# A change to a kernel

A Trainium2 kernel in raw Bass. Each change is traced through the code before it is run; then its result is given, and at the end why.

## The inputs

From the reference program:

~~~python
kernel_name = 'mk_hybrid_d1_jaxref_r8_f5af06'
~~~

The reference program's inputs, by name, type and shape:

~~~text
L0_attn_a_x: float32 [8, 512, 128]
L0_attn_a_norm_w: float32 [128]
L0_attn_a_Wq: float32 [128, 128]
L0_attn_a_Wk: float32 [128, 128]
L0_attn_a_Wv: float32 [128, 128]
L0_attn_a_Wqf: float32 [8, 16]
L0_attn_a_Wkf: float32 [8, 16]
L0_attn_a_Wout: float32 [256, 128]
L0_attn_b_xk: float32 [4, 128, 128]
L0_attn_b_xv: float32 [4, 128, 128]
L0_attn_b_time_decay: float32 [128, 1]
L0_attn_b_time_first: float32 [128, 1]
L0_attn_b_time_mix_k: float32 [1, 1, 128]
L0_attn_b_time_mix_v: float32 [1, 1, 128]
L0_attn_b_time_mix_r: float32 [1, 1, 128]
L0_attn_b_Wk: float32 [128, 128]
L0_attn_b_Wv: float32 [128, 128]
L0_attn_b_Wr: float32 [128, 128]
L0_attn_b_Wo: float32 [128, 128]
L0_ffn_router_w: float32 [128, 8]
L0_ffn_router_b: float32 [8]
L0_ffn_w1: float32 [8, 128, 1024]
L0_ffn_w2: float32 [8, 512, 128]
~~~

## The kernel

This version passes the check below. Parts that the changes do not touch are left out, as marked.

~~~python
import concourse.bass as bass
from concourse import mybir
from contextlib import ExitStack
F32 = mybir.dt.float32
BF16 = mybir.dt.bfloat16
I32 = mybir.dt.int32
U32 = mybir.dt.uint32
ALU = mybir.AluOpType
ACT = mybir.ActivationFunctionType
AX = mybir.AxisListType
P = 128
B = 8
T = 512
TPB = T // P
NT = B * TPB
H = 16
HD = P // H
FEAT = 16
WIN = 64
NW = T // WIN
NP = H // 2
PARTS = 3
ROWS = 6 * HD
HALF = 64
NEG = -1.0e30
E = 8
FFN = 512
KF = FFN // P
ROW = 2 * P + 1
SLOTS = NT + E - 1
EPS_LN = 1e-5
EPS_RMS = 1e-6
EPS_LIN = 1e-6
EPS_RWKV = 1e-8
K_CLAMP = 60.0
PRODUCTS = [(0, 0), (0, 1), (0, 2), (1, 0), (1, 1), (2, 0)]
class Chain:
    def __init__(self, engine, sem):
        self.engine, self.sem, self.base, self.n = engine, sem, 0, 0
    def at(self, base):
        self.base, self.n = base, 0
    def link(self, ins):
        self.n += 1
        ins.then_inc(self.sem, 1)
        self.engine.wait_ge(self.sem, self.base + self.n)
LN = 4
LNT = NT // LN
assert LNT >= 2 * TPB
def part_stats(nc, ch, x, stats, mv, q):
    for t in range(LNT * q, LNT * q + LNT):
        st = nc.vector.bn_stats(stats[:, t, :], x[:, t, :])
    ch.link(st)
    for t in range(LNT * q, LNT * q + LNT):
        last = nc.vector.bn_aggr(mv[:, t, :], stats[:, t, :])
    return last
def build(nc, x_in, norm_w, Wq, Wk, Wv, Wqf, Wkf, Wout, xk_in, xv_in, time_decay, time_first,
          mix_k, mix_v, mix_r, Wk_b, Wv_b, Wr_b, Wo_b, router_w, router_b, w1, w2, out):
    x_tiles = x_in.rearrange("b (t p) d -> p (b t) d", p=P)
    xn_dram = {name: nc.dram_tensor(f"{name}_xn_dram", (NT * P, ROW), F32).ap() for name in ("ffn1", "ffn2")}
    x2_dram = nc.dram_tensor("x2_dram", ((NT + SLOTS) * P, P), F32).ap()
    out_rows = out.rearrange("b t d -> (b t) d")
    with ExitStack() as ctx:
        def sb(name, shape, dt=F32):
            return ctx.enter_context(nc.sbuf_tensor(name, shape, dt))
        X = sb("X", [P, NT, P])
# ... lines 66 to 88 left out
LOADED = 16 * 2
SPLIT = 16 * 18
def plan():
    LIN_UNITS, UNITS = 12, 16
# ... lines 93 to 97 left out
    def extra(kind, b, n):
        jobs.append((kind, b, n, 0, side[0]))
        side[0] = 9 - side[0]
    for b in range(B):
        behind, after, ahead = b > 0, b + 1 < B, b + 2 < B
        for n in range(UNITS):
            jobs += [("unit", b, n, 0, 0), ("unit", b, n, 1, 2)]
            late = 0 if behind else 1
            if n == 0 and behind:
                extra("negmax", b, 0)
            if n == late and ahead:
                extra("turn", b + 2, 0)
            if n in (1, 3) and behind:
                for half in range(2):
                    extra("norm", b - 1, n - 1 + half)
            if n == 2 + late and ahead:
                extra("proj", b + 2, 0)
                extra("proj", b + 2, 1)
            if n == 4 + late:
                if ahead:
                    extra("proj", b + 2, 2)
                if after:
                    extra("v", b + 1, 0)
            if n == 5 and behind:
                extra("back", b - 1, 0)
                extra("back", b - 1, 1)
            if n == 7 and behind:
                extra("out", b - 1, 0)
            if b == 0 and 2 <= n < 8:
                jobs += [("max", 0, m, 0, 4) for m in ((n - 2,) if n < 6 else (2 * n - 8, 2 * n - 7))]
            if b == 0 and n == 8:
                extra("negmax", 0, 0)
            if n >= 8 and after:
                jobs.append(("max", b + 1, n - 8, 0, 4))
    for kind, count in (("norm", 4), ("back", 2), ("out", 1)):
        for n in range(count):
            extra(kind, B - 1, n)
    return jobs
def build_attention(nc, x_tiles, norm_w, Wq, Wk, Wv, Wqf, Wkf, Wout, X, ident, identb, mv, rstd, stats, half):
    LIN = [[(0, 0)], [(1, 0)], [(2, 0), (3, 2 * P)]]
    NL = 4 * len(LIN)
    NU = NL + 4
    RP = 4
    LAG = 3
    SUM = 16
    AWAKE = 64
    GROUPS = [(0, 4), (4, 8), (8, 16), (16, 24), (24, 32)]
    group_of = [next(g for g, (lo, hi) in enumerate(GROUPS) if b * TPB < hi) for b in range(B)]
    jobs = plan()
    parts_dram = nc.dram_tensor("parts_dram", (3, B, len(PRODUCTS), P, T), BF16).ap()
    negmax_dram = nc.dram_tensor("negmax_dram", (B, NP * NW, PARTS * P), BF16).ap()
    with ExitStack() as ctx:
        def sb(name, shape, dt=F32):
            return ctx.enter_context(nc.sbuf_tensor(name, shape, dt))
        def sem(name):
            return ctx.enter_context(nc.semaphore(name))
        def both(name):
            return [sem(name + "_even"), sem(name + "_odd")]
        sc = ctx.enter_context(nc.psum_tensor("scores", [P, 6, T], F32))
        acc = ctx.enter_context(nc.psum_tensor("acc", [P, 2, T], F32))
        qs = [sb(f"qs{u}", [P, NP, T], BF16) for u in range(2)]
        ks = [sb(f"ks{u}", [P, WIN + NP * T], BF16) for u in range(2)]
        k2s = [sb(f"k2s{u}", [P, NP, T], BF16) for u in range(2)]
        maskq = sb("maskq", [P, NW, P], BF16)
        limit = sb("limit", [P, NW, WIN])
        vpad = [sb(f"vpad{u}", [P, NW, H, 32]) for u in range(2)]
        prob = sb("prob", [P, RP, 2, 1024])
        parts = sb("parts", [P, 2, 3, PARTS, T], BF16)
        rem = sb("rem", [P, 3, T])
        hn = sb("hn", [P, 2, TPB, P])
        hT = sb("hT", [P, 2, WIN + T])
        mx = sb("mx", [P, 2, 2, NP, NW // 2])
        nm = sb("nm", [NP * NW, 2, PARTS, P], BF16)
        nr = sb("nr", [NP * NW, P])
        sums_sb = sb("sums_sb", [P, 2, 2, T])
        den, rden = sb("den", [P, 2, TPB * H // 2]), sb("rden", [P, 2, TPB * H // 2])
        ytok = sb("ytok", [P, 2, TPB, P])
        yT = sb("yT", [P, 2, T])
        wo = sb("wo", [P, 2, P])
        wq, wk, wv = sb("wq", [P, P]), sb("wk", [P, P]), sb("wv", [P, P])
        nw = sb("nw", [P, 1])
        wqfT, wkfT = sb("wqfT", [FEAT, HD]), sb("wkfT", [FEAT, HD])
        qrep, krep = sb("qrep", [FEAT, HD, H]), sb("krep", [FEAT, HD, H])
        wqp, wkp = sb("wqp", [P, P]), sb("wkp", [P, P])
        wkpT, wk2 = sb("wkpT", [P, P]), sb("wk2", [P, P])
        same = sb("same", [P, H])
        feat = sb("feat", [P, P])
        r2, t1, hs = sb("r2", [P, NT]), sb("t1", [P, NT]), sb("hs", [P, NT])
        gain, shift = sb("gain", [P, NT]), sb("shift", [P, NT])
        x_in_s, w_in_s, wo_s = [sem(f"x_loaded{g}") for g in range(len(GROUPS))], sem("w_loaded"), sem("wout_loaded")
        const_s, pads_s, vpad_s, maskq_s = sem("consts"), sem("pads_ready"), both("vpad_zeroed"), sem("maskq_ready")
        pch, vch = sem("pool_steps"), sem("dve_steps")
        stat_s, scale_s, resid_s = sem("stats_done"), sem("scales_done"), sem("residual_ready")
        weights_s, feat_s, wkpT_s, wk2_s = sem("weights_ready_q"), sem("feat_done"), sem("wkpT_ready"), sem("wk2_ready")
        feat_ps, wkpT_ps, wk2_ps = sem("feat_psum"), sem("wkpT_psum"), sem("wk2_psum")
        hn_s, hnT_s, hT_s = sem("hn_ready"), sem("hnT_psum"), sem("hT_ready")
        proj_s, v_s = sem("proj_psum"), sem("v_psum")
        part1_s, rest_s, parts_s = sem("first_part"), sem("rest_ready"), sem("parts_ready")
        vready, vmoved = sem("v_spread"), sem("v_moved")
        stored, q_loaded, k_loaded, k2_loaded = (both(n) for n in ("parts_stored", "q_loaded", "k_loaded", "k2_loaded"))
        nm_stored, nm_loaded = both("negmax_stored"), both("negmax_loaded")
        masked_s = sem("lin_masked")
        limit_s, limited = sem("limit_ready"), sem("local_weights_limited")
        mjob, tjob, ujob, njob, bjob, ojob = (sem(n) for n in (
            "max_scores", "negmax_transposed", "unit_scores", "sums_transposed", "y_transposed", "out_ready"))
        maxed, split_s, exped, normed, backed, added = (sem(n) for n in (
            "max_done", "negmax_split", "weights_ready", "normalised", "yT_ready", "out_added"))
        pv_s, copied = sem("unit_summed"), sem("sums_copied")
        pe_go, sp_go = sem("pe_goes"), sem("sp_goes")
        block = ctx.enter_context(nc.Block())
        def wide(bank):
            return sc[:, bank:bank + 2, :].rearrange("p a t -> p (a t)")
        def unit_no(b, n):
            return b * NU + n
        def scores_read(b, n, a):
            return 2 * unit_no(b, n) + a + 1
        def limits(b, n):
            return 2 * ((NU - NL) * b + n - NL) + 2
        def masks(b, n):
            return 2 * (b * NL + n) + 2
        def values(u, odd, s):
            return vpad[u][:].rearrange("p (t o) (h s) r -> p o s t h r", o=2, s=2)[:, odd, s, :, :, SUM * s:SUM * s + HD]
        @block.sync
        def _(sp):
            def load_x(g):
                lo, hi = GROUPS[g]
                sp.dma_start(X[:, lo:hi, :], x_tiles[:, lo:hi, :]).then_inc(x_in_s[g], 16)
            def store(b, n, part):
                u = b % 2
                for m, (kp, qp) in enumerate(PRODUCTS):
                    if (qp if n == 0 else kp) == part:
                        sp.dma_start(parts_dram[n, b, m], parts[:, u, n, part]).then_inc(stored[u], 16)
            def store_all(b):
                for n in range(2):
                    sp.wait_ge(part1_s, 3 * b + n + 1)
                    store(b, n, 0)
                    sp.wait_ge(parts_s, 3 * b + n + 1)
                    for part in range(1, PARTS):
                        store(b, n, part)
                sp.wait_ge(part1_s, 3 * b + 3)
                store(b, 2, 0)
                sp.wait_ge(parts_s, 3 * b + 3)
                for part in range(1, PARTS):
                    store(b, 2, part)
            def load(b, n, dst, loaded):
                src = parts_dram[n, b].rearrange("m (d x h) t -> x (m d) (h t)", x=2, h=NP)
                for hh in range(2):
                    rows = slice(hh * HALF, hh * HALF + ROWS)
                    sp.dma_start(dst(rows), src[hh]).then_inc(loaded[b % 2], 16)
                    if b >= 2:
                        sp.wait_ge(loaded[b % 2], LOADED * (b // 2) + 16 * hh + 16)
            def load_q(b):
                u = b % 2
                load(b, 0, lambda rows: qs[u][rows, :, :].rearrange("r h t -> r (h t)"), q_loaded)
            def load_k(b):
                u = b % 2
                load(b, 1, lambda rows: ks[u][rows, WIN:], k_loaded)
            def load_k2(b):
                u = b % 2
                load(b, 2, lambda rows: k2s[u][rows, :, :].rearrange("r h t -> r (h t)"), k2_loaded)
            def negmax(b):
                u = b % 2
                sp.wait_ge(split_s, b + 1)
                sp.dma_start(negmax_dram[b], nm[:, u].rearrange("k c q -> k (c q)")).then_inc(nm_stored[u], 16)
                sp.wait_ge(nm_stored[u], 16 * (b // 2 + 1))
                rows = negmax_dram[b].rearrange("(h k) (c f q) -> h f c k q", h=2, f=2, q=WIN)
                for hh in range(2):
                    lo = HALF * hh + ROWS
                    for f in range(2):
                        sp.dma_start(qs[u][lo:lo + PARTS, :, :].rearrange("c m (w f q) -> c f (m w) q", f=2, q=WIN)[:, f],
                                     rows[hh, f]).then_inc(nm_loaded[u], 16)
            load_x(0)
# ... lines 270 to 297 left out
            for b in range(B):
                negmax(b)
                if b + 2 < B:
                    store_all(b + 2)
                    sp.wait_ge(stored[b % 2], SPLIT * (b // 2 + 2))
                    sp.wait_ge(exped, scores_read(b, NL - 1, 1))
                    load_k2(b + 2)
                    sp.wait_ge(exped, scores_read(b, NU - 1, 1))
                    load_q(b + 2)
                    load_k(b + 2)
        @block.gpsimd
        def _(pool):
            ch = Chain(pool, pch)
            def scales(g):
                part = slice(*GROUPS[g])
                pool.wait_ge(stat_s, g + 1)
                ch.link(nc.gpsimd.tensor_scalar(t1[:, part], mv[:, part, 1], EPS_LN, None, ALU.add))
                ch.link(nc.gpsimd.tensor_tensor(rstd[:, part], t1[:, part], half[:, part], ALU.pow))
                ch.link(nc.gpsimd.tensor_tensor(t1[:, part], rstd[:, part], rstd[:, part], ALU.mult))
                ch.link(nc.gpsimd.tensor_tensor(t1[:, part], t1[:, part], mv[:, part, 1], ALU.mult))
                ch.link(nc.gpsimd.tensor_scalar(t1[:, part], t1[:, part], EPS_RMS, None, ALU.add))
                ch.link(nc.gpsimd.tensor_tensor(r2[:, part], t1[:, part], half[:, part], ALU.pow))
                nc.gpsimd.tensor_tensor(hs[:, part], rstd[:, part], r2[:, part], ALU.mult).then_inc(scale_s, 1)
            nc.gpsimd.memset(half[:], -0.5)
            ch.link(nc.gpsimd.memset(same[:], 0.0))
            ch.link(nc.gpsimd.memset(ident[:], 0.0))
            nc.gpsimd.affine_select(out=ident[:], in_=ident[:], compare_op=ALU.not_equal, fill=1.0,
                                    base=0, pattern=[[-1, P]], channel_multiplier=1)
            for d in range(HD):
                ch.link(nc.gpsimd.affine_select(out=same[:], in_=same[:], compare_op=ALU.not_equal, fill=0.5,
                                                base=-H * d, pattern=[[-1, H]], channel_multiplier=1))
            ch.link(nc.gpsimd.tensor_copy(identb[:], ident[:]))
            nc.gpsimd.memset(hT[:, :, 0:WIN], 0.0).then_inc(const_s, 1)
            scales(0)
            scales(1)
            scales(2)
            ch.link(nc.gpsimd.memset(maskq[:], 0.0))
            for lo in (0, WIN):
                m = maskq[lo:lo + WIN, :, :]
                ch.link(nc.gpsimd.affine_select(out=m, in_=m, compare_op=ALU.is_ge, fill=NEG, base=0,
                                                pattern=[[0, NW], [1, P]], channel_multiplier=-1))
                ch.link(nc.gpsimd.affine_select(out=m, in_=m, compare_op=ALU.is_ge, fill=NEG, base=WIN,
                                                pattern=[[0, NW], [-1, P]], channel_multiplier=1))
            nc.gpsimd.memset(maskq[:, 0, 0:WIN], NEG).then_inc(maskq_s, 1)
            ch.link(nc.gpsimd.memset(limit[:], 3.0e38))
            ch.link(nc.gpsimd.affine_select(out=limit[0:WIN], in_=limit[0:WIN], compare_op=ALU.is_ge, fill=0.0, base=0,
                                            pattern=[[0, NW], [-1, WIN]], channel_multiplier=1))
            ch.link(nc.gpsimd.affine_select(out=limit[WIN:], in_=limit[WIN:], compare_op=ALU.is_ge, fill=0.0, base=0,
                                            pattern=[[0, NW], [1, WIN]], channel_multiplier=-1))
            nc.gpsimd.memset(limit[0:WIN, 0, :], 0.0).then_inc(limit_s, 1)
            ch.link(nc.gpsimd.memset(vpad[1][:], 0.0))
            for s in range(2):
                nc.gpsimd.memset(vpad[1][:].rearrange("p w (h s) r -> p (w h) s r", s=2)
                                 [:, :, s, SUM * s + HD:SUM * s + HD + 1], 1.0).then_inc(vpad_s[1], 1)
            for kind, b, n, a, slot in jobs:
                if kind == "v":
                    u = b % 2
                    pool.wait_ge(vready, 2 * b + 2)
                    if b:
                        pool.wait_ge(masked_s, masks(b - 1, 5 if b == 1 else 4))
                    else:
                        pool.wait_ge(vpad_s[1], 2)
                    for s in range(2):
                        ch.link(nc.gpsimd.tensor_copy(values(u, 0, s)[WIN:], values(u, 1, s)[0:WIN]))
                        ch.link(nc.gpsimd.tensor_copy(values(u, 0, s)[0:WIN, 1:], values(u, 1, s)[WIN:, 0:TPB - 1]))
                    pool.sem_inc(vmoved, 1)
                if kind == "unit" and n < NL:
                    pool.wait_ge(exped, scores_read(b, n, a))
                    for kc, col in LIN[n % len(LIN)]:
                        m = prob[:, n % RP, a, :].rearrange("p (h n) -> p h n", h=2)[:, :, col:col + P]
                        sel = nc.gpsimd.affine_select(out=m, in_=m, compare_op=ALU.is_ge, fill=0.0, base=0,
                                                      pattern=[[0, 2], [1, P]], channel_multiplier=-1)
                    sel.then_inc(masked_s, 1)
                if (kind, b, a) == ("unit", 0, 1) and n in (4, 7):
                    scales(3 if n == 4 else 4)
                if (kind, b, n, a) == ("unit", 0, 9, 1):
                    ch.link(nc.gpsimd.tensor_scalar(shift[:], mv[:, :, 0], -1.0, None, ALU.mult))
                    ch.link(nc.gpsimd.tensor_tensor(shift[:], shift[:], rstd[:], ALU.mult))
                    ch.link(nc.gpsimd.tensor_scalar(gain[:], rstd[:], 1.0, None, ALU.add))
                if (kind, n, a) == ("unit", NL, 0):
                    pool.wait_ge(hn_s, b + 1)
                    for t in range(b * TPB, b * TPB + TPB):
                        r = nc.gpsimd.tensor_scalar(X[:, t, :], X[:, t, :], gain[:, t:t + 1], shift[:, t:t + 1],
                                                    ALU.mult, ALU.add)
                    r.then_inc(resid_s, 1)
        @block.scalar
        def _(act):
            for kind, b, n, a, slot in jobs:
                u = b % 2
                ps = sc[:, slot, :]
                if kind == "kweight":
                    act.wait_ge(wkpT_ps, 1)
                    nc.scalar.activation(wkpT[:], ps[:, 0:P], ACT.Copy).then_inc(wkpT_s, 1)
                if kind == "k2weight":
                    act.wait_ge(wk2_ps, 1)
                    nc.scalar.activation(wk2[:], ps[:, 0:P], ACT.Copy).then_inc(wk2_s, 1)
                if kind == "turn":
                    act.wait_ge(hnT_s, b + 1)
                    if b == 0:
                        act.wait_ge(const_s, 1)
                    nc.scalar.activation(hT[:, u, WIN:], ps[:, 0:T], ACT.Copy).then_inc(hT_s, 1)
                if kind == "proj":
                    act.wait_ge(proj_s, 3 * b + n + 1)
                    if b >= 2 and n == 0:
                        act.wait_ge(stored[u], SPLIT * (b // 2))
                    nc.scalar.activation(parts[:, u, n, 0, :], ps, ACT.Copy).then_inc(part1_s, 1)
                if kind == "v":
                    act.wait_ge(v_s, b + 1)
                    act.wait_ge(vpad_s[u], 2)
                    if b >= 2:
                        act.wait_ge(pv_s, (b - 1) * NU)
                    for s in range(2):
                        nc.scalar.activation(values(u, 1, s), ps[:, 0:T].rearrange("p (t h s d) -> p s t h d", t=TPB, s=2, d=HD)[:, s],
                                             ACT.Copy).then_inc(vready, 1)
                if kind == "back":
                    act.wait_ge(bjob, 2 * b + n + 1)
                    nc.scalar.activation(yT[:, n, :], ps, ACT.Copy).then_inc(backed, 1)
                if kind == "unit":
                    act.wait_ge(ujob, scores_read(b, n, a))
                    if unit_no(b, n) >= RP:
                        act.wait_ge(pv_s, unit_no(b, n) - RP + 1)
                    if n < NL:
                        w = max(col + (TPB - kc) * P for kc, col in LIN[n % len(LIN)])
                        nc.scalar.activation(prob[:, n % RP, a, :].rearrange("p (h n) -> p h n", h=2)[:, :, 0:w],
                                             sc[:, slot:slot + 2, 0:w],
                                             ACT.Square, bias=1.0).then_inc(exped, 1)
                    else:
                        nc.scalar.activation(prob[:, n % RP, a, :], wide(slot), ACT.Exp, scale=float(HD) ** -0.5)\
                            .then_inc(exped, 1)
        @block.vector
        def _(dve):
            V = nc.vector
            ch = Chain(dve, vch)
            def statistics(g):
                lo, hi = GROUPS[g]
                dve.wait_ge(x_in_s[g], 16)
                for t in range(lo, hi):
                    st = V.bn_stats(stats[:, t, :], X[:, t, :])
                ch.link(st)
                for t in range(lo, hi):
                    last = V.bn_aggr(mv[:, t, :], stats[:, t, :])
                last.then_inc(stat_s, 1)
            def tokens_in(b):
                dve.wait_ge(scale_s, group_of[b] + 1)
                if b >= 2:
                    dve.wait_ge(hnT_s, b - 1)
                for t in range(TPB):
                    k = b * TPB + t
                    h = V.tensor_scalar(hn[:, b % 2, t, :], X[:, k, :], mv[:, k, 0:1], hs[:, k:k + 1], ALU.subtract,
                                        ALU.mult)
                h.then_inc(hn_s, 1)
            def copy_sums(b, c):
                last = (NL // 2 - 1, NL - 1, NL + 1, NU - 1)[c]
                dve.wait_ge(pv_s, unit_no(b, last) + 1)
                V.tensor_copy(sums_sb[:, c // 2, c % 2, :], acc[:, c % 2, :]).then_inc(copied, 1)
            def limit_weights(b, n):
                if (b, n) == (0, NL):
                    dve.wait_ge(limit_s, 1)
                for a in range(2):
                    dve.wait_ge(exped, scores_read(b, n, a))
                    w = prob[:, n % RP, a, :].rearrange("p (h t) -> p h t", h=2)
                    V.tensor_tensor(w, w, limit[:].rearrange("p w q -> p (w q)").unsqueeze(1).broadcast_to([P, 2, T]),
                                    ALU.min).then_inc(limited, 1)
            copy_at = {}
            for b in range(B):
                for c, last in enumerate((NL // 2 - 1, NL - 1, NL + 1, NU - 1)):
                    copy_at[unit_no(b, last) + LAG] = (b, c)
            V.memset(ks[0][:], 1.0).then_inc(pads_s, 1)
            statistics(0)
            dve.wait_ge(w_in_s, 96)
            for dst, w in ((wqp, wq), (wkp, wk)):
                V.tensor_scalar(dst[:].rearrange("p (d h) -> p h d", h=H), w[:].rearrange("p (h d) -> p h d", d=HD),
                                nw[:], None, ALU.mult)
            V.tensor_scalar(wv[:], wv[:], nw[:], None, ALU.mult)
            V.tensor_copy(qrep[:], wqfT[:].unsqueeze(2).broadcast_to([FEAT, HD, H]))
            V.tensor_copy(krep[:], wkfT[:].unsqueeze(2).broadcast_to([FEAT, HD, H])).then_inc(weights_s, 1)
            statistics(1)
            for kind, b, n, a, slot in jobs:
                u = b % 2
                ps = sc[:, slot, :]
                if kind == "feat":
                    dve.wait_ge(const_s, 1)
                    dve.wait_ge(feat_ps, 1)
                    V.tensor_tensor(feat[:].rearrange("p (d h) -> p d h", h=H), ps[:, 0:P].rearrange("p (d h) -> p d h", h=H),
                                    same[:].unsqueeze(1).broadcast_to([P, HD, H]), ALU.mult).then_inc(feat_s, 1)
                    tokens_in(0)
                if kind == "k2weight":
                    tokens_in(1)
                if kind == "proj":
                    dve.wait_ge(part1_s, 3 * b + n + 1)
                    ch.link(V.tensor_tensor(rem[:, n], ps, parts[:, u, n, 0, :], ALU.subtract))
                    V.sem_inc(rest_s, 1)
                    ch.link(V.tensor_copy(parts[:, u, n, 1, :], rem[:, n]))
                    V.tensor_tensor(parts[:, u, n, 2, :], rem[:, n], parts[:, u, n, 1, :], ALU.subtract)\
# ... lines 492 to 503 left out
                if kind == "negmax":
                    dve.wait_ge(tjob, b + 1)
                    tr = ps[0:NP * NW, 0:P]
                    ch.link(V.tensor_copy(nm[:, u, 0, :], tr))
                    ch.link(V.tensor_tensor(nr[:], tr, nm[:, u, 0, :], ALU.subtract))
                    ch.link(V.tensor_copy(nm[:, u, 1, :], nr[:]))
                    V.tensor_tensor(nm[:, u, 2, :], nr[:], nm[:, u, 1, :], ALU.subtract).then_inc(split_s, 1)
                if kind == "norm":
# ... lines 512 to 516 left out
                    V.tensor_tensor(ytok[:, n // 2, half_t * g:half_t * g + half_t].rearrange("p t (h d) -> p (t h) d", d=HD),
                                    s[:, :, 0:HD], rden[:, g].unsqueeze(2).broadcast_to([P, half_t * H, HD]),
                                    ALU.mult).then_inc(normed, 1)
                if kind == "out":
# ... lines 521 to 524 left out
                if kind == "max":
                    dve.wait_ge(mjob, b * NP + n + 1)
                    V.tensor_reduce(mx[:, u, :, n, :], sc[:, slot:slot + 2, :].rearrange("p h (w k) -> p h w k", k=P), AX.X, ALU.max,
                                    negate=True).then_inc(maxed, 1)
                if kind == "unit" and a == 0 and unit_no(b, n) and (n - 1) % NU >= NL:
                    limit_weights(*divmod(unit_no(b, n) - 1, NU))
                if kind == "unit" and a == 1:
                    if unit_no(b, n) in copy_at:
                        copy_sums(*copy_at[unit_no(b, n)])
                    if n == NU - 2 and b + 3 < B:
                        tokens_in(b + 3)
                    if (b, n) == (B - 1, NU - 1):
                        limit_weights(b, n)
                        copy_sums(B - 1, 2)
                        copy_sums(B - 1, 3)
        @block.tensor
        def _(pe):
            free = [None] * 6
            def take(bank, banks, reader, value):
                for used in {free[k] for k in range(bank, bank + banks)} - {None}:
                    pe.wait_ge(*used)
                    pe.sem_inc(pe_go, 1)
                free[bank:bank + banks] = [(reader, value)] * banks
            def half_of(hh):
                return slice(HALF * hh, HALF * hh + HALF)
            def lin_scores(u, j, part, a, slot):
                p = j + 4 * a
                for kc, col in LIN[part]:
                    for hh in range(2):
                        rows = slice(HALF * hh, HALF * hh + ROWS)
                        mm = nc.tensor.matmul(sc[:, slot + hh, col:col + T - P * kc], k2s[u][rows, p, P * kc:P * kc + P],
                                              qs[u][rows, p, P * kc:], start=True, stop=True)
                return mm
            def win_scores(u, j, a, slot):
                p = j + 4 * a
                for w in range(NW):
                    for hh in range(2):
                        rows = slice(HALF * hh, HALF * hh + ROWS + PARTS)
                        mm = nc.tensor.matmul(sc[:, slot + hh, WIN * w:WIN * w + WIN], ks[u][rows, T * p + WIN * w:T * p + WIN * w + P],
                                              qs[u][rows, p, WIN * w:WIN * w + WIN], start=True, stop=True)
                return mm
            def max_scores(u, m, slot):
                tiles = [(hh, f) for hh in range(2) for f in range(2)]
                for hh, f in tiles:
                    nc.tensor.matmul(sc[half_of(f), slot + hh, :], identb[half_of(hh), half_of(hh)],
                                     maskq[half_of(hh), f::2, :], start=True, stop=False,
                                     skip_group_check=True)
                for wq in range(NW // 2):
                    for hh, f in tiles:
                        rows = slice(HALF * hh, HALF * hh + ROWS)
                        w = 2 * wq + f
                        mm = nc.tensor.matmul(sc[half_of(f), slot + hh, P * wq:P * wq + P],
                                              qs[u][rows, m, WIN * w:WIN * w + WIN],
                                              ks[u][rows, T * m + WIN * w:T * m + WIN * w + P], start=False, stop=True,
                                              skip_group_check=True)
                return mm
            def sums(u, n):
                if n < NL:
                    j, todo = n // len(LIN), [(2 * kc + 1, P * kc, T - P * kc, [T * hh + col for hh in range(2)])
                                              for kc, col in LIN[n % len(LIN)]]
                    opens = n % len(LIN) == 0 and j % 2 == 0
                else:
                    j, todo = n - NL, [(w, WIN * w, WIN, [T * hh + WIN * w for hh in range(2)]) for w in range(NW)]
                    opens = j % 2 == 0
                for x, (w, col, width, at) in enumerate(todo):
                    for a in range(2):
                        for hh in range(2):
                            g = a + 2 * hh
                            mm = nc.tensor.matmul(acc[32 * g:32 * g + 32, j // 2, col:col + width],
                                                  vpad[u][:, w, 4 * g + j, :], prob[:, n % RP, a, at[hh]:at[hh] + width],
                                                  start=opens and x == 0, stop=True, skip_group_check=True)
                return mm
            def unit_sums(b, n):
                if n == 0:
                    pe.wait_ge(vready, 2 * b + 2)
                opens = (0, NL // 2, NL, NL + 2)
                if n in opens and 4 * b + opens.index(n) >= 2:
                    pe.wait_ge(copied, 4 * b + opens.index(n) - 1)
                if n == NL:
                    pe.wait_ge(vmoved, b + 1)
                if n < NL:
                    pe.wait_ge(masked_s, masks(b, n))
                else:
                    pe.wait_ge(limited, limits(b, n))
                sums(b % 2, n).then_inc(pv_s, 1)
            for kind, b, n, a, slot in jobs:
                u = b % 2
                if kind == "feat":
                    take(slot, 1, feat_s, 1)
                    pe.wait_ge(weights_s, 1)
                    nc.tensor.matmul(sc[:, slot, 0:P], krep[:].rearrange("f d h -> f (d h)"),
                                     qrep[:].rearrange("f d h -> f (d h)"), start=True, stop=True).then_inc(feat_ps, 1)
                if kind == "kweight":
                    take(slot, 1, wkpT_s, 1)
                    pe.wait_ge(const_s, 1)
                    nc.tensor.transpose(sc[:, slot, 0:P], wkp[:], ident[:]).then_inc(wkpT_ps, 1)
                if kind == "k2weight":
                    take(slot, 1, wk2_s, 1)
                    pe.wait_ge(feat_s, 1)
                    pe.wait_ge(wkpT_s, 1)
                    nc.tensor.matmul(sc[:, slot, 0:P], wkpT[:], feat[:], start=True, stop=True).then_inc(wk2_ps, 1)
                if kind == "turn":
                    take(slot, 1, hT_s, b + 1)
                    pe.wait_ge(hn_s, b + 1)
                    for t in range(TPB):
                        tr = nc.tensor.transpose(sc[:, slot, P * t:P * t + P], hn[:, u, t, :], ident[:])
                    tr.then_inc(hnT_s, 1)
                if kind == "proj":
                    take(slot, 1, rest_s, 3 * b + n + 1)
                    pe.wait_ge(hT_s, b + 1)
                    if (b, n) == (0, 2):
                        pe.wait_ge(wk2_s, 1)
                    nc.tensor.matmul(sc[:, slot, :], (wqp, wkp, wk2)[n][:], hT[:, u, WIN:], start=True, stop=True)\
                        .then_inc(proj_s, 1)
                if kind == "v":
                    take(slot, 1, vready, 2 * b + 2)
                    for t in range(TPB):
                        mm = nc.tensor.matmul(sc[:, slot, P * t:P * t + P], hT[:, u, WIN + P * t:WIN + P * t + P], wv[:],
                                              start=True, stop=True)
                    mm.then_inc(v_s, 1)
                if kind == "unit":
                    if (b, n, a) == (0, 0, 0):
                        pe.wait_ge(const_s, 1)
                        for k in range(AWAKE):
                            nc.tensor.matmul(acc[:, k % 2, :], identb[:], identb[:].unsqueeze(1).broadcast_to([P, TPB, P]),
                                             start=True, stop=True)
                    if a == 0 and n == 0:
                        pe.wait_ge(q_loaded[u], LOADED * (b // 2 + 1))
                        pe.sem_inc(pe_go, 1)
                        pe.wait_ge(k2_loaded[u], LOADED * (b // 2 + 1))
                        pe.sem_inc(pe_go, 1)
                    if a == 0 and n == NL:
                        pe.wait_ge(nm_loaded[u], 64 * (b // 2 + 1))
                        pe.sem_inc(pe_go, 1)
                        pe.wait_ge(maskq_s, 1)
                        pe.sem_inc(pe_go, 1)
                    take(slot, 2, exped, scores_read(b, n, a))
                    if n < NL:
                        lin_scores(u, n // len(LIN), n % len(LIN), a, slot).then_inc(ujob, 1)
                    else:
                        win_scores(u, n - NL, a, slot).then_inc(ujob, 1)
                    if a == 0 and unit_no(b, n) >= LAG:
                        unit_sums(*divmod(unit_no(b, n) - LAG, NU))
                    if (b, n, a) == (B - 1, NU - 1, 1):
                        for m in range(NU - LAG, NU):
                            unit_sums(b, m)
                if kind == "max":
                    take(slot, 2, maxed, b * NP + n + 1)
                    if n == 0:
                        pe.wait_ge(q_loaded[u], LOADED * (b // 2 + 1))
                        pe.sem_inc(pe_go, 1)
                        pe.wait_ge(k_loaded[u], LOADED * (b // 2 + 1))
                        pe.sem_inc(pe_go, 1)
                        pe.wait_ge(maskq_s, 1)
                        pe.sem_inc(pe_go, 1)
                    max_scores(u, n, slot).then_inc(mjob, 1)
                if kind == "negmax":
                    take(slot, 1, split_s, b + 1)
                    pe.wait_ge(maxed, b * NP + NP)
                    nc.tensor.transpose(sc[0:NP * NW, slot, 0:P], mx[:, u].rearrange("p h m w -> p (h m w)"),
                                        ident[:]).then_inc(tjob, 1)
                if kind == "norm":
# ... lines 687 to 700 left out
                if kind == "out":
                    take(slot, 1, added, b + 1)
                    if b == 0:
                        pe.wait_ge(wo_s, 8 * 16)
                        pe.sem_inc(pe_go, 1)
                    pe.wait_ge(backed, 2 * b + 2)
                    for t in range(TPB):
# ... lines 708 to 711 left out
def normalise_tokens(nc, dve, ch, X, xn, stats, mv, rstd, stat_s, scale_s, xn_s, ready=None):
# ... lines 713 to 724 left out
def norm_scale(nc, pool, ch, mv, rstd, half, q, stat_s, scale_s):
    part = slice(LNT * q, LNT * q + LNT)
    pool.wait_ge(stat_s, q + 1)
    ch.link(nc.gpsimd.tensor_scalar(rstd[:, part], mv[:, part, 1], EPS_LN, None, ALU.add))
    nc.gpsimd.tensor_tensor(rstd[:, part], rstd[:, part], half[:, part], ALU.pow).then_inc(scale_s, 1)
def build_route(nc, name, X, xn, ident, mv, rstd, stats, half, router_w, router_b, tokens, expert,
                pmax, xn_dram, weights):
    HALVES = NT // 2
    with ExitStack() as ctx:
        def sb(n, shape, dt=F32):
            return ctx.enter_context(nc.sbuf_tensor(f"{name}_{n}", shape, dt))
        def sem(n):
            return ctx.enter_context(nc.semaphore(f"{name}_{n}"))
        trp = ctx.enter_context(nc.psum_tensor(f"{name}_trp", [P, 2, T], F32))
        logit_ps = ctx.enter_context(nc.psum_tensor(f"{name}_logit_ps", [P, NT, E], F32))
        cnt_ps = ctx.enter_context(nc.psum_tensor(f"{name}_cnt_ps", [P, 2, 512], F32))
        token_ps = ctx.enter_context(nc.psum_tensor(f"{name}_token_ps", [P, 3, SLOTS], F32))
# ... lines 742 to 747 left out
        before, oneb = sb("before", [P, P], BF16), sb("oneb", [P, P], BF16)
# ... lines 749 to 793 left out
        def _(pool):
            ch = Chain(pool, pch)
            ch.link(nc.gpsimd.memset(before[:], 1.0))
            nc.gpsimd.affine_select(out=before[:], in_=before[:], compare_op=ALU.is_gt, fill=0.0, base=0,
                                    pattern=[[1, P]], channel_multiplier=-1).then_inc(const_s, 1)
            nc.gpsimd.memset(oneb[:], 1.0).then_inc(const_s, 1)
            nc.gpsimd.memset(ones[:], 1.0).then_inc(const_s, 1)
            nc.gpsimd.iota(weight[:], [[-1, E]], base=E, channel_multiplier=0,
                           allow_small_or_imprecise_dtypes=True).then_inc(const_s, 1)
            ch.link(nc.gpsimd.iota(slotno[:], [[P, SLOTS]], base=0, channel_multiplier=0,
                                   allow_small_or_imprecise_dtypes=True))
            for dst, step, base, mul in ((edge, P, 0, 0), (lanes, 1, 0, 0), (tileno, 1, 0, 0), (part, 1, 0, 1),
                                         (spare, P, NT * P, 1)):
                nc.gpsimd.iota(dst[:], [[step, dst.shape[-1]]], base=base, channel_multiplier=mul,
                               allow_small_or_imprecise_dtypes=True).then_inc(const_s, 1)
            for q in range(LN):
                norm_scale(nc, pool, ch, mv, rstd, half, q, stat_s, scale_s)
            pool.wait_ge(tile_s, 1)
            nc.gpsimd.tensor_tensor(intile[:, :, 0, :], intile[:, :, 2, :], tileno[:].unsqueeze(2).broadcast_to([P, NT, SLOTS]),
                                    ALU.mult).then_inc(lane_s, 1)
        @block.scalar
        def _(act):
            for b in range(B):
                act.wait_ge(tr_s, b + 1)
                if b >= 2:
                    act.wait_ge(logit_s, b - 1)
                nc.scalar.activation(xT[:, b % 2, :], trp[:, b % 2, :], ACT.Copy).then_inc(xT_s, 1)
            act.wait_ge(shift_s, 1)
            nc.scalar.activation(ex[:], ex[:], ACT.Exp).then_inc(exp_s, 1)
            act.wait_ge(tile_s, 1)
            act.wait_ge(const_s, 9)
            nc.scalar.activation(intile[:, :, 1, :], intile[:, :, 2, :], ACT.Copy, scale=part[:]).then_inc(lane_s, 1)
# ... lines 826 to 855 left out
        def _(dve):
            V = nc.vector
# ... lines 858 to 863 left out
            wide = [P, NT, E]
            ch.link(V.tensor_tensor(logit[:], logit_ps[:], rb[:].unsqueeze(1).broadcast_to(wide), ALU.add))
            ch.link(V.tensor_reduce(best[:], logit[:], AX.X, ALU.max))
            top = best[:].unsqueeze(2).broadcast_to(wide)
            V.tensor_tensor(ex[:], logit[:], top, ALU.subtract).then_inc(shift_s, 1)
            ch.link(V.tensor_tensor(eq[:], logit[:], top, ALU.is_equal))
            ch.link(V.tensor_tensor(cand[:], eq[:], weight[:].unsqueeze(1).broadcast_to(wide), ALU.mult))
            ch.link(V.tensor_reduce(first[:], cand[:], AX.X, ALU.max))
            V.tensor_tensor(hotb[:].rearrange("p e t -> p t e"), cand[:], first[:].unsqueeze(2).broadcast_to(wide),
                            ALU.is_equal).then_inc(hot_s, 1)
            dve.wait_ge(exp_s, 1)
# ... lines 875 to 887 left out
            ch.link(V.tensor_tensor(off[:], off[:], before_e[:, :, 0], ALU.subtract))
            ch.link(V.tensor_tensor(place[:], before_e, off[:].unsqueeze(2).broadcast_to([P, E, NT]), ALU.add))
            ch.link(V.tensor_tensor(place[:].rearrange("p e t -> p (e t)"), cnt_ps[:, 0, 0:E * NT],
                                    place[:].rearrange("p e t -> p (e t)"), ALU.add))
# ... lines 892 to 916 left out
def build_experts(nc, name, ident, w1s, w2s, expert, tokens, xn_dram, rows_out):
    R = 8
    Q = 4
    AHEAD = 5
    with ExitStack() as ctx:
        def sb(n, shape, dt=F32):
            return ctx.enter_context(nc.sbuf_tensor(f"{name}_{n}", shape, dt))
        sems = []
        def sem(n):
            sems.append(nc.alloc_semaphore(f"{name}_{n}"))
            return sems[-1]
        ctx.callback(nc.all_engine_barrier)
        ctx.callback(nc.clear_and_free_semaphores, sems)
        up = ctx.enter_context(nc.psum_tensor(f"{name}_up", [P, 2, 2, FFN], F32))
        xT_ps = ctx.enter_context(nc.psum_tensor(f"{name}_xT_ps", [P, 512], F32))
        y_ps = ctx.enter_context(nc.psum_tensor(f"{name}_y_ps", [P, 2, 512], F32))
# ... lines 933 to 937 left out
        wa_s, wg_s, tr_s, xT_s, a_s, g_s, silu_s, hg_s, y_s, yo_s, pe_go, pool_go = (sem(n) for n in (
            "a_weights", "g_weights", "x_transposed", "xT_ready", "a_psum", "g_psum", "silu_done", "hidden_ready", "y_psum", "y_ready", "pe_goes",
            "pool_goes"))
        block = ctx.enter_context(nc.Block())
        def uses(s):
            return 16 * (s // R + 1)
        @block.gpsimd
        def _(pool):
            def load(s):
                nc.gpsimd.indirect_dma_start(
                    out=xt[:, s % R, :], out_offset=None, in_=xn_dram,
                    in_offset=bass.IndirectOffsetOnAxis(ap=tokens[:, s, 0:1], axis=0)).then_inc(loaded[s % R], 16)
# ... lines 950 to 964 left out
            def weights(s):
                act.reg_load(number[s % 2], expert[0:1, s:s + 1])
                e = act.snap(number[s % 2], min_val=0, max_val=E - 1)
                if s >= 2:
                    act.wait_ge(a_s, s - 1)
                nc.scalar.activation(w1c[:, s % 2, 0, :], w1s[:, bass.ds(e, 1)].rearrange("p e a n -> p (e a) n")[:, 0, :],
                                     ACT.Copy).then_inc(wa_s, 1)
# ... lines 972 to 982 left out
            def scaled(v):
                dve.wait_ge(y_s, v + 1)
                if v >= R:
                    dve.wait_ge(stored[v % R], uses(v - R))
                nc.vector.scalar_tensor_tensor(yo[:, v % R, :], y_ps[:, v % 2, 0:P], xt[:, v % R, P:P + 1],
                                               xt[:, v % R, P + 1:], ALU.mult, ALU.add).then_inc(yo_s, 1)
            number = [dve.alloc_register(f"{name}_g_expert{u}") for u in range(2)]
            def weights(s):
                dve.reg_load(number[s % 2], expert[0:1, s:s + 1])
                e = dve.snap(number[s % 2], min_val=0, max_val=E - 1)
                if s >= 2:
                    dve.wait_ge(g_s, s - 1)
                nc.vector.tensor_copy(w1c[:, s % 2, 1, :], w1s[:, bass.ds(e, 1)].rearrange("p e a n -> p (e a) n")[:, 1, :])                    .then_inc(wg_s, 1)
# ... lines 996 to 1017 left out
            def transpose_x(s):
                return nc.tensor.transpose(xT_ps[:, 0:P], xt[:, s % R, 0:P], ident[:])
            def expert_of(s):
                return pe.snap(number[s % R], min_val=0, max_val=E - 1)
            def first_layer(s, a):
                for k in range(KF):
                    mm = nc.tensor.matmul(up[:, s % 2, a, P * k:P * k + P], w1c[:, s % 2, a, P * k:P * k + P], xT[:, s % R, :],
                                          start=True, stop=True)
                return mm
            def second_layer(s):
                w = w2s[:, bass.ds(expert_of(s), 1)].rearrange("p e k n -> p (e k) n")
                pe.wait_ge(hg_s, s + 1)
                if s >= 2:
                    pe.wait_ge(yo_s, s - 1)
                pe.sem_inc(pe_go, 1)
                for k in range(KF):
                    mm = nc.tensor.matmul(y_ps[:, s % 2, 0:P], hgT[:, s % Q, k, :], w[:, k, :], start=k == 0,
                                          stop=k == KF - 1)
                mm.then_inc(y_s, 1)
# ... lines 1037 to 1057 left out
def build_rwkv(nc, X, x2_dram, xn, ident, mv, rstd, stats, half, time_decay, time_first, mix_k, mix_v, mix_r,
               Wk_b, Wv_b, Wr_b, Wo_b):
    LEAD = 3
    with ExitStack() as ctx:
        def sb(n, shape, dt=F32):
            return ctx.enter_context(nc.sbuf_tensor(f"rwkv_{n}", shape, dt))
        sems = []
        def sem(n):
            sems.append(nc.alloc_semaphore(f"rwkv_{n}"))
            return sems[-1]
        ctx.callback(nc.all_engine_barrier)
        ctx.callback(nc.clear_and_free_semaphores, sems)
        ps = ctx.enter_context(nc.psum_tensor("rwkv_ps", [P, 2, 3, T], F32))
        turn_ps = ctx.enter_context(nc.psum_tensor("rwkv_turn", [P, T], F32))
        out_ps = ctx.enter_context(nc.psum_tensor("rwkv_out", [P, T], F32))
# ... lines 1073 to 1093 left out
        pe_go = sem("pe_goes")
        block = ctx.enter_context(nc.Block())
        def tiles(b):
            return slice(TPB * b, TPB * b + TPB)
        @block.sync
        def _(sp):
            for b in range(B):
                sp.dma_start(X[:, tiles(b), :],
                             x2_dram[T * b:T * b + T, :].rearrange("(t p) d -> p t d", p=P)).then_inc(got[b], 16)
# ... lines 1103 to 1106 left out
            def scales(b):
                pool.wait_ge(stat_s, b + 1)
                ch.link(nc.gpsimd.tensor_scalar(rstd[:, tiles(b)], mv[:, tiles(b), 1], EPS_LN, None, ALU.add))
                ch.link(nc.gpsimd.tensor_tensor(rstd[:, tiles(b)], rstd[:, tiles(b)], half[:, tiles(b)], ALU.pow))
                ch.link(nc.gpsimd.tensor_tensor(shift[:, tiles(b)], mv[:, tiles(b), 0], rstd[:, tiles(b)], ALU.mult))
                nc.gpsimd.tensor_scalar(shift[:, tiles(b)], shift[:, tiles(b)], -1.0, None, ALU.mult).then_inc(scale_s, 1)
            def output(b):
                pool.wait_ge(rd_s, b + 1)
                pool.wait_ge(num_s, b + 1)
                if b >= 2:
                    pool.wait_ge(out_s, b - 1)
                nc.gpsimd.tensor_tensor(o[:, b % 2, :], num[:, b % 2, :], rd[:, b % 2, :], ALU.mult).then_inc(o_s, 1)
# ... lines 1119 to 1152 left out
            def tokens_in(b):
                act.wait_ge(scale_s, b + 1)
                for t in range(TPB * b, TPB * b + TPB):
                    n = nc.scalar.activation(xn[:, t, 0:P], X[:, t, :], ACT.Identity, scale=rstd[:, t:t + 1],
                                             bias=shift[:, t:t + 1])
                n.then_inc(xn_s, 1)
            def turned(b):
                act.wait_ge(xtr_s, b + 1)
                nc.scalar.activation(xT[:, b, 1:], turn_ps[:], ACT.Copy).then_inc(xT_s, 1)
            def result(b):
                act.wait_ge(out_s, b + 1)
                nc.scalar.activation(X[:, tiles(b), :].rearrange("p t d -> p (t d)"), out_ps[:], ACT.Copy).then_inc(add_s, 1)
# ... lines 1165 to 1171 left out
            def key(b):
                act.wait_ge(kmin_s, b + 1)
                if b >= 2:
                    act.wait_ge(sk_s, b - 1)
                    act.wait_ge(kv_s, b - 1)
                nc.scalar.activation(kc[:, b % 2, :], kmin[:, b % 2, :], ACT.Exp).then_inc(kc_s, 1)
# ... lines 1178 to 1204 left out
            def turn(b):
                pe.wait_ge(xn_s, b + 1)
                if b:
                    pe.wait_ge(xT_s, b)
                for t in range(TPB):
                    tr = nc.tensor.transpose(turn_ps[:, P * t:P * t + P], xn[:, TPB * b + t, 0:P], ident[:])
                tr.then_inc(xtr_s, 1)
            def products(b):
                u = b % 2
                pe.wait_ge(xT_s, b + 1)
                for k, s in enumerate((k_s, v_s, r_s)):
                    nc.tensor.matmul(ps[:, u, k, :], wcur[:, k, :], xT[:, b, 1:], start=True, stop=False)
                    nc.tensor.matmul(ps[:, u, k, :], wold[:, k, :], xT[:, b, 0:T], start=False, stop=True).then_inc(s, 1)
            def out(b):
                pe.wait_ge(o_s, b + 1)
                if b:
                    pe.wait_ge(add_s, b)
                nc.tensor.matmul(out_ps[:], ident[:], X[:, tiles(b), :].rearrange("p t d -> p (t d)"), start=True,
                                 stop=False, skip_group_check=True)
                for t in range(TPB):
                    mm = nc.tensor.matmul(out_ps[:, P * t:P * t + P], o[:, b % 2, P * t:P * t + P], wT[:, 3, :],
                                          start=False, stop=True, skip_group_check=True)
                mm.then_inc(out_s, 1)
# ... lines 1228 to 1247 left out
        def _(dve):
            V = nc.vector
            ch = Chain(dve, vch)
            def statistics(b):
                dve.wait_ge(got[b], 16)
                for t in range(TPB * b, TPB * b + TPB):
                    st = V.bn_stats(stats[:, t, :], X[:, t, :])
                ch.link(st)
                for t in range(TPB * b, TPB * b + TPB):
                    last = V.bn_aggr(mv[:, t, :], stats[:, t, :])
                last.then_inc(stat_s, 1)
            def clamp(b):
                dve.wait_ge(k_s, b + 1)
                V.tensor_scalar(kmin[:, b % 2, :], ps[:, b % 2, 0, :], K_CLAMP, None, ALU.min).then_inc(kmin_s, 1)
            def reciprocal(b):
                dve.wait_ge(dr_s, b + 1)
                if b >= 2:
                    dve.wait_ge(o_s, b - 1)
                V.reciprocal(rd[:, b % 2, :], dr[:, b % 2, :]).then_inc(rd_s, 1)
# ... lines 1267 to 1300 left out
_INS = ['L0_attn_a_x','L0_attn_a_norm_w','L0_attn_a_Wq','L0_attn_a_Wk','L0_attn_a_Wv','L0_attn_a_Wqf','L0_attn_a_Wkf','L0_attn_a_Wout','L0_attn_b_xk','L0_attn_b_xv','L0_attn_b_time_decay','L0_attn_b_time_first','L0_attn_b_time_mix_k','L0_attn_b_time_mix_v','L0_attn_b_time_mix_r','L0_attn_b_Wk','L0_attn_b_Wv','L0_attn_b_Wr','L0_attn_b_Wo','L0_ffn_router_w','L0_ffn_router_b','L0_ffn_w1','L0_ffn_w2']
def kernel(**inputs):
# ... lines 1303 to 1308 left out
    for name in _INS:
        a = _np.ascontiguousarray(inputs[name])
        arrays[f"in_{name}_dram"] = a
        args.append(nc.dram_tensor(f"in_{name}_dram", a.shape, _mybir.dt.from_np(a.dtype), kind="ExternalInput").ap())
    out = nc.dram_tensor("out_dram", (8, 512, 128), _mybir.dt.float32, kind="ExternalOutput").ap()
# ... lines 1314 to 1317 left out
~~~

## The check

Each version is built for the chip and then run in the instruction-level simulator with its race detector on. The run must end, and the outputs must be finite and agree with the reference within bounds. A version can fail by a data race, a semaphore race, a deadlock, NaN or inf, wrong values, a read of memory that it has not written, or a refusal by the build. The simulator fills memory that was never written with NaN and refuses most reads of bytes that still belong to an earlier tile. The race detector takes semaphore waits and drains, with what follows from them, as order. Queue order serves between TensorE's matmuls and transposes, except in the row-tile case below; on another engine it does not order a compute instruction's write after an earlier compute instruction's read, whatever the distance. It also counts as data races, when nothing orders them, two engines on one PSUM bank and 32-partition quadrant, reads included; two matmuls from different row tiles of one tiling mode into one bank and quadrant; and two Pool instructions in which different Q7 cores both read or both write the same 16 partitions, the cores being counted from each operand's start partition. A wait on an engine's compute instruction covers its earlier compute instructions. Most reads of SBUF or PSUM bytes last written under another tensor's name are refused, padding included.

## Change 1, to the kernel above

~~~diff
--- before.py
+++ after.py
@@ -197,7 +197,7 @@
         stored, q_loaded, k_loaded, k2_loaded = (both(n) for n in ("parts_stored", "q_loaded", "k_loaded", "k2_loaded"))
         nm_stored, nm_loaded = both("negmax_stored"), both("negmax_loaded")
         masked_s = sem("lin_masked")
-        limit_s, limited = sem("limit_ready"), sem("local_weights_limited")
+        limit_s, limited, cut_s = sem("limit_ready"), sem("local_weights_limited"), sem("local_weights_cut")
         mjob, tjob, ujob, njob, bjob, ojob = (sem(n) for n in (
             "max_scores", "negmax_transposed", "unit_scores", "sums_transposed", "y_transposed", "out_ready"))
         maxed, split_s, exped, normed, backed, added = (sem(n) for n in (
@@ -212,7 +212,7 @@
         def scores_read(b, n, a):
             return 2 * unit_no(b, n) + a + 1
         def limits(b, n):
-            return 2 * ((NU - NL) * b + n - NL) + 2
+            return (NU - NL) * b + n - NL + 1
         def masks(b, n):
             return 2 * (b * NL + n) + 2
         def values(u, odd, s):
@@ -368,6 +368,14 @@
                         sel = nc.gpsimd.affine_select(out=m, in_=m, compare_op=ALU.is_ge, fill=0.0, base=0,
                                                       pattern=[[0, 2], [1, P]], channel_multiplier=-1)
                     sel.then_inc(masked_s, 1)
+                if kind == "unit" and n >= NL and a == 1:
+                    pool.wait_ge(exped, scores_read(b, n, 1))
+                    w = prob[:, n % RP, 1, :].rearrange("p (h w q) -> p h w q", h=2, w=NW)
+                    ch.link(nc.gpsimd.affine_select(out=w, in_=w, compare_op=ALU.is_ge, fill=0.0, base=WIN,
+                                                    pattern=[[0, 2], [0, NW], [1, WIN]], channel_multiplier=-1))
+                    ch.link(nc.gpsimd.affine_select(out=w, in_=w, compare_op=ALU.is_ge, fill=0.0, base=0,
+                                                    pattern=[[0, 2], [0, NW], [-1, WIN]], channel_multiplier=1))
+                    nc.gpsimd.memset(w[0:WIN, :, 0, :], 0.0).then_inc(cut_s, 1)
                 if (kind, b, a) == ("unit", 0, 1) and n in (4, 7):
                     scales(3 if n == 4 else 4)
                 if (kind, b, n, a) == ("unit", 0, 9, 1):
@@ -453,11 +461,10 @@
             def limit_weights(b, n):
                 if (b, n) == (0, NL):
                     dve.wait_ge(limit_s, 1)
-                for a in range(2):
-                    dve.wait_ge(exped, scores_read(b, n, a))
-                    w = prob[:, n % RP, a, :].rearrange("p (h t) -> p h t", h=2)
-                    V.tensor_tensor(w, w, limit[:].rearrange("p w q -> p (w q)").unsqueeze(1).broadcast_to([P, 2, T]),
-                                    ALU.min).then_inc(limited, 1)
+                dve.wait_ge(exped, scores_read(b, n, 0))
+                w = prob[:, n % RP, 0, :].rearrange("p (h t) -> p h t", h=2)
+                V.tensor_tensor(w, w, limit[:].rearrange("p w q -> p (w q)").unsqueeze(1).broadcast_to([P, 2, T]),
+                                ALU.min).then_inc(limited, 1)
             copy_at = {}
             for b in range(B):
                 for c, last in enumerate((NL // 2 - 1, NL - 1, NL + 1, NU - 1)):
@@ -606,6 +613,8 @@
                     pe.wait_ge(masked_s, masks(b, n))
                 else:
                     pe.wait_ge(limited, limits(b, n))
+                    pe.sem_inc(pe_go, 1)
+                    pe.wait_ge(cut_s, limits(b, n))
                 sums(b % 2, n).then_inc(pv_s, 1)
             for kind, b, n, a, slot in jobs:
                 u = b % 2
~~~

### Trace

1. Hunks in order.
   - (a) New semaphore `cut_s`.
   - (b) `limits(b, n)` goes from two counts per window unit to one.
   - (c) Pool, at `unit` jobs with `n >= NL` and `a == 1`, waits on `exped`, runs two linked `affine_select`s on `prob[:, n % RP, 1, :]`, then a memset that increments `cut_s`.
   - (d) DVE `limit_weights` handles only half `a = 0`: one `exped` wait and one `limited` increment.
   - (e) PE `unit_sums` waits on `limited`, increments `pe_go`, then waits on `cut_s`.

2. Constants. NL = 4·3 = 12, NU = 16, RP = 4, LAG = 3, NW = 8, WIN = 64. The window units are n = 12..15, using prob slots 0..3. Counting the printed attention semaphores gives 65, so 66 with `cut_s`. The core has 256, and the attention names live in a context that is left before the next stage.

3. Do the counts match? `limits(0,12) = 1`, `limits(0,15) = 4`, `limits(3,13) = 12+1+1 = 14`, `limits(7,15) = 28+3+1 = 32`. DVE calls `limit_weights` at the a = 0 job of the following unit when `(n - 1) % NU >= NL`. For n = 13, 14, 15 that covers 12, 13, 14 of the same batch, and n = 0 with b > 0 covers (b-1, 15). The last is `(B - 1, NU - 1)` at a = 1. The total is 8·4 = 32, in unit order. Pool makes one `cut_s` increment per (b, n, 1), again 32 in unit order. Only DVE increments `limited` and only Pool increments `cut_s`, so the waits are met at exactly the intended instruction. No other printed line uses `limits` or `limited`.

4. Is the Pool mask the one that `limit` held? In `limit`, partition p < 64 keeps q <= p. The select on `limit[WIN:]` keeps q >= p', with p' = p - 64. `limit[0:WIN, 0, :]` is 0. The first new select has value 64 - p + q. For p = 0..63 it is at least 1, so everything is kept; for p = 64 it is q, all kept; for p = 127 it is q - 63, so only q = 63 is kept, as before. The second has value p - q: p = 0 keeps q = 0, p = 63 keeps all, p >= 64 keeps all. The memset clears window 0 on partitions 0..63 for both h. The three together give the same mask. `maskq` agrees: query p keeps keys p to p+64.

5. Shapes. `prob[:, slot, 1, :]` is 1024 elements = 2·8·64, flat index 512h + 64w + q. ACT writes it from `wide(slot)`, two banks of 512, the same order. PE reads `at = T * hh + WIN * w`, width 64. The select pattern `[[0, 2], [0, NW], [1, WIN]]` matches the three free dims, and three element dims beside the partition fit the operand encoding of the Trainium skill (SBUF page), which carries later dims as step/count pairs in a 4-D layout. `w[0:WIN, :, 0, :]` is [64, 2, 64]. All operands are fp32 in SBUF, so Pool's lack of PSUM access is not touched.

6. Does dropping `min` with 3.0e38 matter for half 1? Kept entries have had the negated window maximum added through the rows `ROWS:ROWS+PARTS`, so their exponentials stay near or below 1 and the cap never acts. Masked entries are replaced by fill 0.0. Window 0 pads on partitions 0..63 are zeroed by the memset as they were by the limit. The initialisation of `ks[1]` pads is left out, but the earlier `min` read the same scores.

7. Pool hazards inside the new block. Select 1 is linked: `pch` is incremented and waited on. Select 2 is linked too. The memset therefore starts after select 2 has completed. Both selects start at partition 0 with 128 partitions and the memset starts at 0 with 64, so cores 0..3 serve the partitions they serve everywhere. The memset has no wait behind it; what follows on Pool? After (b,12,1) comes (b,13,1), in slot 1. After (b,15,1) comes (b+1,0,0), in slot 0, while the memset wrote slot 3. Residual `X` work at (b,12,0) precedes the cut and touches other bytes.

8. Is `pch` still unambiguous? Each link waits for its own count before the next link, so the 64 extra links only shift later values, which `Chain` computes in program order.

9. ACT against Pool and DVE on a slot. Pool waits `scores_read(b, n, 1)`: for (0,12) that is 26, the 26th ACT exp/square, which wrote this half. DVE waits 25, half 0, and touches only half 0. Did the removed DVE wait for the a = 1 value guard something else? The remaining DVE readers of PSUM wait on `mjob`, `tjob`, `part1_s` or `pv_s` for their own data; `tokens_in` waits `scale_s` and `hnT_s`. None of the printed ones takes its order from `exped`. The `norm` and `out` waits are left out in part, though their data come from `njob` and PE output, not from the exp of half 1.

10. Reuse of slot n % 4. ACT for unit U waits `pv_s >= U - 3`, so unit U-4 has been summed. Where U-4 is a window unit, its PE matmuls sit behind both `limited` and `cut_s`. Take U = 16, batch 1 unit 0: the wait is `pv_s >= 13`, which covers unit 12, behind `limited >= 1` and `cut_s >= 1`. The Pool writes and reads of slot 0 are thus ordered before the new ACT write. The next Pool mask on slot 0, at unit 16, follows `exped`, hence all of that.

11. PE waits: at n = 12 the queue has `copied`, `vmoved`, `limited`, a `pe_go` increment, then `cut_s`. The printed code has the same wait/increment form at `q_loaded`. Nothing printed waits on `pe_go`.

12. Can Pool's new wait close a cycle? Pool at (b,12,1) needs ACT's exp of that half, which needs PE scores and `pv_s` for unit 8. PE reached those sums at unit 11, needing `masked_s` for unit 8, issued by Pool earlier. At (b,15,1) Pool needs exp 15, which needs sums of unit 11, masked earlier. At unit 16, a = 0, PE issues the scores and then sums unit 13, needing `cut_s` 2, already issued by Pool from job 13. ACT `v` for batch 2 waits `pv_s >= 16`, which PE issues at unit 18; its job lies after unit (1,4), and the cuts of batch 0 are before it in Pool order. Pool `v` waits `vready` and `masked_s`, as before. At the end, PE after (7,15,1) sums units 13, 14, 15 with `cut_s` up to 32, issued by Pool at its final job and dependent only on exp 255 and 256. No cycle closes.

13. Weighing. Counts, mask geometry, link order and slot reuse all hold. The riskiest new access is Pool's in-place cut of half 1, closed toward ACT by `pool.wait_ge(exped, scores_read(b, n, 1))` and toward PE by `pe.wait_ge(cut_s, limits(b, n))`. What remains is a builder rule for a three-dim select pattern, of which nothing adverse is visible. The forecast is a pass.

Verdict before the run: it passes the check (chance of passing: 90 in 100).

### Result

The version passed the check. It also gave the right result on a Trainium2 chip.

## Why change 1 passed

A near version failed with a data race:

~~~text
RaceCondition: Serialization hazard (Pool instruction with Q7 core 4 reading SBUF partitions 64-79 then Pool instruction with Q7 core 0 reading SBUF partitions 64-79): the earlier instruction is Pool instruction #114 and engine Pool is only synchronized with Pool instructions through #104 when the current instruction issues; two Q7 cores both reading, or both writing, the same 16 SBUF partitions at the same time can corrupt data and hang the Pool engine (seen on trn2 hardware). Make the Pool engine wait for the earlier instruction's completion before it issues the current one.
Earlier instruction:
[cut]
~~~

From that version to this one:

~~~diff
--- before.py
+++ after.py
@@ -372,8 +372,8 @@
                     pool.wait_ge(exped, scores_read(b, n, 1))
                     w = prob[:, n % RP, 1, :].rearrange("p (h w q) -> p h w q", h=2, w=NW)
-                    nc.gpsimd.affine_select(out=w[WIN:], in_=w[WIN:], compare_op=ALU.is_ge, fill=0.0, base=0,
-                                            pattern=[[0, 2], [0, NW], [1, WIN]], channel_multiplier=-1)
-                    nc.gpsimd.affine_select(out=w[0:WIN, :, 1:, :], in_=w[0:WIN, :, 1:, :], compare_op=ALU.is_ge, fill=0.0,
-                                            base=0, pattern=[[0, 2], [0, NW - 1], [-1, WIN]], channel_multiplier=1)
+                    ch.link(nc.gpsimd.affine_select(out=w, in_=w, compare_op=ALU.is_ge, fill=0.0, base=WIN,
+                                                    pattern=[[0, 2], [0, NW], [1, WIN]], channel_multiplier=-1))
+                    ch.link(nc.gpsimd.affine_select(out=w, in_=w, compare_op=ALU.is_ge, fill=0.0, base=0,
+                                                    pattern=[[0, 2], [0, NW], [-1, WIN]], channel_multiplier=1))
                     nc.gpsimd.memset(w[0:WIN, :, 0, :], 0.0).then_inc(cut_s, 1)
                 if (kind, b, a) == ("unit", 0, 1) and n in (4, 7):
~~~

The riskiest point is the first Pool instruction of the new block, because nothing makes Pool wait for its own preceding instruction. The line `pool.wait_ge(exped, scores_read(b, n, 1))` waits on ACT. At unit (0,12) the preceding Pool work is the four residual `tensor_scalar`s over `X[:, t, :]`, which are full width and start at partition 0, so core 4 serves partitions 64-79.

The near version began with `out=w[WIN:], in_=w[WIN:]`. That operand starts at partition 64, so core 0 serves 64-79, which is the clash the message reports. The message cuts the pair. Counting from the linked `gain` op gives six LIN selects in units 10 and 11, then four `tensor_scalar`s: ten instructions, the distance from #104 to #114. The earlier one is therefore likely the last residual `tensor_scalar`.

The passing version uses `out=w, in_=w` over all 128 partitions, with `base=WIN` moving the diagonal. Every core then keeps the partitions it served before, and no Pool wait is needed in front. The rule, that cores are counted from the operand's start partition and different cores must not both read or both write the same 16 partitions unordered, comes from the message and the check. The two `ch.link`s order the overlapping selects and the memset, which also starts at partition 0. The old `limit[WIN:]` select was safe because a `ch.link` stood before it.

The trace in hindsight. The forecast was right. Step 7 decided it, with "Both selects start at partition 0 with 128 partitions". One phrase there is false: "the partitions they serve everywhere". The `v` copies writing `values(u, 0, s)[WIN:]` start at 64, so core 0 serves 64-79 in them; they are kept apart by the `masked_s` wait (for b = 0 the `vpad_s[1]` wait) and their links. Step 7 named the residual work before the first select but weighed only its bytes, not its missing wait and its core map, where the near version failed. Step 13 named Pool's in-place cut as the riskiest access but weighed it only toward ACT and PE, not toward Pool's own preceding instruction. The recounted numbers hold: 65 semaphores before the change, 32 counts each, 64 extra links, waits 25 and 26, `pv_s` 13. The pass settles step 13's doubt about the select pattern. Step 9 rested partly on left-out `norm` and `out` lines, and its list of waits misses `feat_ps`, on which the DVE `feat` read of PSUM waits; its conclusion stands.

To carry over. When masking work moves to Pool, compare the start partition of each new operand with that of every preceding Pool instruction that has not been waited for. A slice starting at partition 64 after a full-width operation, where both read or both write the same 16 partitions, needs a Pool wait or an explicit drain, while a full-width select with a shifted `base` keeps the core map.
